# A change to a kernel

A Trainium2 kernel in Tile for eight cores. Each change is traced through the code before it is run; then its result is given, and at the end why.

## The inputs

From the reference program:

~~~python
kernel_name = 'mk_decoder_preln_d1_seqx_r8_f31f26'
~~~

The reference program's inputs, by name, type and shape, before any split over the cores:

~~~text
x: bfloat16 [16, 128, 128]
ctx_512: bfloat16 [16, 128, 64]
L0_attn_A_log: bfloat16 [128, 16]
L0_attn_D_param: bfloat16 [128]
L0_attn_Wd: bfloat16 [128, 128]
L0_attn_bd: bfloat16 [128]
L0_attn_WB: bfloat16 [128, 16]
L0_attn_bB: bfloat16 [16]
L0_attn_WC: bfloat16 [128, 16]
L0_attn_bC: bfloat16 [16]
L0_attn_Wr: bfloat16 [128, 4]
L0_attn_br: bfloat16 [4]
L0_attn_up_w: bfloat16 [4, 128, 512]
L0_attn_up_b: bfloat16 [4, 512]
L0_attn_down_w: bfloat16 [4, 512, 128]
L0_attn_down_b: bfloat16 [4, 128]
L0_attn_ln_w: bfloat16 [128]
L0_attn_ln_b: bfloat16 [128]
L0_xattn_Wq: bfloat16 [128, 128]
L0_xattn_bq: bfloat16 [128]
L0_xattn_Wk: bfloat16 [64, 128]
L0_xattn_bk: bfloat16 [128]
L0_xattn_Wv: bfloat16 [64, 128]
L0_xattn_bv: bfloat16 [128]
L0_ffn_wg: bfloat16 [128, 8]
L0_ffn_fc1_w: bfloat16 [8, 512, 128]
L0_ffn_fc1_b: bfloat16 [8, 512]
L0_ffn_fc2_w: bfloat16 [8, 512, 128]
L0_ffn_fc2_b: bfloat16 [8, 128]
L0_ffn_ln_gamma: bfloat16 [128]
L0_ffn_ln_beta: bfloat16 [128]
~~~

## The kernel

This version passes the check below. Lines that stand in the diff are not repeated here, as marked.

~~~python
import ml_dtypes
import numpy as np
from concourse import dve_ops, mybir
from concourse.kernels.custom_comms.mesh import tile_mesh_allgather_device
import concourse.bass as bass
F32 = mybir.dt.float32
BF = mybir.dt.bfloat16
F16 = mybir.dt.float16
I32 = mybir.dt.int32
U32 = mybir.dt.uint32
A = mybir.AluOpType
AF = mybir.ActivationFunctionType
X = mybir.AxisListType.X
CORES = ("core_a", "core_b", "hbm")
# ... lines 15 to 20 stand in the diff
def kernel(tc, ins, outs):
    nc = tc.nc
    v, act, pool, pe, sp = nc.vector, nc.scalar, nc.gpsimd, nc.tensor, nc.sync
    def P(name):
# ... lines 25 to 31 stand in the diff
    for r in range(8):
        before[r, :, :r] = 1.0
    before_d = nc.inline_tensor(before, "before")
    iota_d = nc.inline_tensor(np.tile(np.arange(8, dtype=np.float32), (128, 1)), "iota8")
# ... lines 36 to 43 stand in the diff
            n_big[0] += 1
            return pbig.tile(shape, dt, tag="big", name=f"big{n_big[0]}")
        def small(shape, dt=F32):
            n_big[0] += 1
            return psm.tile(shape, dt, tag="sm", name=f"sm{n_big[0]}")
        def load(name, shape, ap, eng, dt=BF):
# ... lines 50 to 219 stand in the diff
                    v.tensor_tensor(out=h[b][:, :, t : t + 1], in0=aa[b][:, :, t : t + 1], in1=h[b][:, :, t - 1 : t], op=A.mult)
                    v.tensor_tensor(out=h[b][:, :, t : t + 1], in0=h[b][:, :, t : t + 1], in1=bt[b][:, :, t : t + 1], op=A.add)
                    src = h[b]
                else:
# ... lines 224 to 235 stand in the diff
                pe.transpose(tp[:64, b, :], ctx[:, b, :], kbf[:])
            pe.transpose(tp[:, 2, :], wq[:], kbf[:])
            ctxT = w.tile([64, NB, 128], BF, name="ctxT")
            wqT = w.tile([128, 128], BF, name="wqT")
            act.copy(ctxT[:], tp[:64, 0:NB, :])
            act.copy(wqT[:], tp[:, 2, :])
            kp = small([128, NB, 128])
            pe.matmul(kp[:].rearrange("p b k -> p (b k)"), wkk[:], ctxT[:].rearrange("p b k -> p (b k)"), start=True, stop=True)
            kT = w.tile([128, NB, 128], F16, name="kT")
            bk32 = w.tile([D, 1], F32, name="bk32")
            pool.tensor_copy(bk32[:], bkc[:])
            act.activation(kT[:], kp[:], AF.Identity, bias=bk32[:])
            mp = small([128, NB, 128])
            pe.matmul(mp[:].rearrange("p b k -> p (b k)"), wqT[:], kT[:].rearrange("p b k -> p (b k)"), start=True, stop=True)
# ... lines 250 to 298 stand in the diff
            act.activation(hid[:], p[:], AF.Silu)
# ... lines 300 to 308 stand in the diff
            v.max_index(ix[:], m8[:], lg[b][:])
            ixf = wk.tile([T, 1], F32, name="ixf")
            v.tensor_copy(ixf[:], ix[:, 0:1])
            nd = wk.tile([T, E1], F32, name="nd")
            v.tensor_scalar(out=nd[:], in0=lg[b][:, 0:E1], scalar1=m8[:, 0:1], scalar2=None, op0=A.subtract)
            pr = wk.tile([T, E1], F32, name="pr")
            pool.tensor_tensor(out=pr[:], in0=econst[:, 0:E1], in1=nd[:], op=A.pow)
            sm = wk.tile([T, 1], F32, name="smx")
            v.reduce_sum(out=sm[:], in_=pr[:], axis=X)
# ... lines 318 to 326 stand in the diff
            acc = ss
            for e in range(E1):
                nacc = wk.tile([T, D], F32, name=f"acc{e % 2}")
                v.scalar_tensor_tensor(out=nacc[:], in0=yo[:, e, :], scalar=g[:, e : e + 1], in1=acc[:], op0=A.mult, op1=A.add)
                acc = nacc
            mv = mean_var("ln1", acc[:])
            rs = rstd_pool("ln1", mv)
            t = wk.tile([T, D], F32, name="lt")
            v.scalar_tensor_tensor(out=t[:], in0=acc[:], scalar=mv[:, 0:1], in1=lnw[:], op0=A.subtract, op1=A.mult)
            x1 = wk.tile([T, D], F32, name="x1")
            v.scalar_tensor_tensor(out=x1[:], in0=t[:], scalar=rs[:], in1=x0b[:, b, :], op0=A.mult, op1=A.add)
            return x1
        def norm_T(name, src):
            mv = mean_var(name, src[:])
            rs = rstd_pool(name, mv)
            n = wk.tile([T, D], F16, name=f"n_{name}")
            v.tensor_scalar(out=n[:], in0=src[:], scalar1=mv[:, 0:1], scalar2=rs[:], op0=A.subtract, op1=A.mult)
            p = small([128, T], F16)
            pe.transpose(p[:], n[:], id16)
            nT = wk.tile([128, T], F16, name=f"nT_{name}")
            v.tensor_copy(nT[:], p[:])
            return n, nT
# ... lines 349 to 363 stand in the diff
            o = small([T, 132])
            pe.matmul(o[:, 0:129], pT[:], vaug[:, b, 0:129], start=True, stop=True)
            rc = wk.tile([T, 1], F32, name="rc")
            v.reciprocal(rc[:], o[:, 128:129])
            x2 = wk.tile([T, D], F32, name="x2")
            v.scalar_tensor_tensor(out=x2[:], in0=o[:, 0:128], scalar=rc[:], in1=x1[:], op0=A.mult, op1=A.add)
            return x2
        mk = w.tile([T, NB, 16], F16, name="mk")
        gt = w.tile([T, NB, 16], F32, name="gt")
        def route2(b, nT):
            lp = small([T, E2])
            pe.matmul(lp[:], nT[:], wg[:], start=True, stop=True)
            l8 = wk.tile([T, 8], F32, name="l8")
            v.tensor_copy(l8[:], lp[:])
            m8 = wk.tile([T, 8], F32, name="m82")
            ix = wk.tile([T, 8], U32, name="ix2")
            v.max(out=m8[:], in_=l8[:])
            v.max_index(ix[:], m8[:], l8[:])
            ixf = wk.tile([T, 2], F32, name="ixf2")
            v.tensor_copy(ixf[:], ix[:, 0:2])
            for k in range(2):
                v.tensor_scalar(out=mk[:, b, 8 * k : 8 * k + 8], in0=iota[:], scalar1=ixf[:, k : k + 1], scalar2=None, op0=A.is_equal)
            d = wk.tile([T, 1], F32, name="d2")
            v.tensor_tensor(out=d[:], in0=m8[:, 1:2], in1=m8[:, 0:1], op=A.subtract)
            r = wk.tile([T, 2], F32, name="r2")
            pool.tensor_tensor(out=r[:, 1:2], in0=econst[:, 0:1], in1=d[:], op=A.pow)
            g = wk.tile([T, 2], F32, name="gg2")
            v.tensor_scalar(out=g[:, 0:1], in0=r[:, 1:2], scalar1=1.0, scalar2=None, op0=A.add)
            v.reciprocal(g[:, 0:1], g[:, 0:1])
            v.tensor_tensor(out=g[:, 1:2], in0=g[:, 0:1], in1=r[:, 1:2], op=A.mult)
# ... lines 394 to 408 stand in the diff
        def capacity():
            ct = small([128, 3, 16])
            pe.matmul(ct[:, 2, :], one16, mk[:, 0, :], start=True, stop=False)
            pe.matmul(ct[:, 2, :], one16, mk[:, 1, :], start=False, stop=True)
            mine = w.tile([128, 16], F32, name="cnt_mine")
            v.tensor_copy(mine[:], ct[:, 2, :])
            pe.matmul(ct[:, 0, :], tri16, mk[:, 0, :], start=True, stop=True)
            pe.matmul(ct[:, 1, :], one16, mk[:, 0, :], start=True, stop=False)
            pe.matmul(ct[:, 1, :], tri16, mk[:, 1, :], start=False, stop=True)
            cum = w.tile([128, 2, 16], F32, name="cum")
            v.tensor_copy(cum[:], ct[:, 0:2, :])
            tile_mesh_allgather_device(tc, cnt_all[:], mine[:], "R p f -> S p R f", replica_groups=GROUPS)
            pm = w.tile([128, 8, 16], F32, name="pm")
            v.tensor_tensor(out=pm[:], in0=cnt_all[:], in1=bef[:].unsqueeze(2).to_broadcast([128, 8, 16]), op=A.mult)
            base = w.tile([128, 16], F32, name="base")
            v.reduce_sum(out=base[:], in_=pm[:].rearrange("p r j -> p j r"), axis=X)
            tot = w.tile([128, 8], F32, name="tot")
            v.reduce_sum(out=tot[:], in_=cnt_all[:, :, 0:8].rearrange("p r j -> p j r"), axis=X)
            v.tensor_tensor(out=base[:, 8:16], in0=base[:, 8:16], in1=tot[:], op=A.add)
            v.tensor_tensor(out=cum[:], in0=cum[:], in1=base[:].unsqueeze(1).to_broadcast([128, 2, 16]), op=A.add)
            v.scalar_tensor_tensor(out=cum[:], in0=cum[:], scalar=CAP + 0.5, in1=gt[:], op0=A.is_le, op1=A.mult)
            v.tensor_tensor(out=gfin[:], in0=cum[:, :, 0:8], in1=cum[:, :, 8:16], op=A.add)
# ... lines 431 to 441 stand in the diff
            v.scalar_tensor_tensor(out=t[:], in0=acc[:], scalar=mv[:, 0:1], in1=gam[:], op0=A.subtract, op1=A.mult)
            o = w.tile([T, D], BF, name=f"o{b}")
            v.scalar_tensor_tensor(out=o[:], in0=t[:], scalar=rs[:], in1=x2b[:], op0=A.mult, op1=A.add)
# ... lines 445 to 480 stand in the diff
~~~

## The check

Each version is built for the chip and then run in the instruction-level simulator with its race detector on. The run must end, and the outputs must be finite and agree with the reference within bounds. A version can fail by a data race, a semaphore race, a deadlock, NaN or inf, wrong values, a read of memory that it has not written, or a refusal by the build. The simulator fills memory that was never written with NaN and refuses most reads of bytes that still belong to an earlier tile. Tile gives a tile its slot at its first write; tiles of one tag take their slots in the order in which the code first writes them, while other ready work may be reordered; a deadlock over slots is found when the kernel is built. The race detector takes semaphore waits and drains, with what follows from them, as order. Queue order serves between TensorE's matmuls and transposes, except in the row-tile case below; on another engine it does not order a compute instruction's write after an earlier compute instruction's read, whatever the distance. It also counts as data races, when nothing orders them, two engines on one PSUM bank and 32-partition quadrant, reads included; two matmuls from different row tiles of one tiling mode into one bank and quadrant; and two Pool instructions in which different Q7 cores both read or both write the same 16 partitions, the cores being counted from each operand's start partition. A wait on an engine's compute instruction covers its earlier compute instructions. Most reads of SBUF or PSUM bytes last written under another tensor's name are refused, padding included.

## Change 1, to the kernel above

~~~diff
--- before.py
+++ after.py
@@ -15,6 +15,7 @@
 NB, T, D, S = 2, 128, 128, 16
 E1, E2, C = 4, 8, 4
 CAP = 640.0
+WARM = 14
 GROUPS = [list(range(8))]
 def input_shard_spec():
     return {"x": (CORES, None, None), "ctx_512": (CORES, None, None)}
@@ -25,7 +26,7 @@
         return ins[name].ap() if hasattr(ins[name], "ap") and callable(ins[name].ap) else ins[name][:]
     eye = np.eye(128)
     tri = np.triu(np.ones((128, 128)))
-    c16 = np.concatenate([eye, tri, np.ones((128, 128))], 1).astype(np.float16)
+    c16 = np.concatenate([eye, tri, np.ones((128, 128)), np.eye(128, 1) @ np.ones((1, 128))], 1).astype(np.float16)
     c16_d = nc.inline_tensor(c16, "c16")
     cbf_d = nc.inline_tensor(eye.astype(ml_dtypes.bfloat16), "cbf")
     before = np.zeros((8, 128, 8), np.float32)
@@ -36,8 +37,8 @@
     with (
         tc.sbuf_pool(name="w", bufs=1) as w,
         tc.sbuf_pool(name="wk", bufs=2) as wk,
-        tc.psum_pool(name="big", bufs=3) as pbig,
-        tc.psum_pool(name="sm", bufs=2) as psm,
+        tc.psum_pool(name="big", bufs=2) as pbig,
+        tc.psum_pool(name="sm", bufs=4) as psm,
     ):
         n_big = [0]
         def big(shape, dt=F32):
@@ -50,170 +51,187 @@
             t = w.tile(shape, dt, name=name)
             eng.dma_start(out=t[:], in_=ap)
             return t
+        def padded(name, shape):
+            t = w.tile(shape, BF, name=name)
+            pool.memset(t[:], 0.0)
+            return t
         def bc(ap, n=128):
             return ap[:].unsqueeze(0).to_broadcast([n, ap.shape[0]])
-        x_tok = load("x_tok", [T, NB, D], P("x").rearrange("b t d -> t b d"), sp)
-        k16 = load("k16", [128, 384], c16_d[:, :], act, F16)
+        warm = w.tile([128, 512], F16, name="warm")
+        v.memset(warm[:], 0.0)
+        eps5 = w.tile([128, 1], F32, name="eps5")
+        v.memset(eps5[:], 1e-5)
+        nc.scalar.preload_act_table_set("natural_log_exp_and_others")
+        x_tok = w.tile([T, NB, D], BF, name="x_tok")
+        for b in range(NB):
+            sp.dma_start(out=x_tok[:, b, :], in_=P("x")[b])
+        k16 = load("k16", [128, 512], c16_d[:, :], act, F16)
+        alog = load("alog", [D, S], P("L0_attn_A_log")[:, :], act)
+        wbc = padded("wbc", [D, 128])
+        bbc = padded("bbc", [128, 1])
         wd = load("wd", [D, D], P("L0_attn_Wd")[:, :], sp)
-        wb = load("wb", [D, S], P("L0_attn_WB")[:, :], act)
-        wc = load("wc", [D, S], P("L0_attn_WC")[:, :], sp)
-        alog = load("alog", [D, S], P("L0_attn_A_log")[:, :], act)
-        bd = load("bd", [D, 1], P("L0_attn_bd").unsqueeze(1), sp)
-        bBr = load("bBr", [1, S], P("L0_attn_bB").unsqueeze(0), sp)
-        bCr = load("bCr", [1, S], P("L0_attn_bC").unsqueeze(0), sp)
+        sp.dma_start(out=wbc[:, 0:S], in_=P("L0_attn_WB")[:, :])
+        act.dma_start(out=wbc[:, S : 2 * S], in_=P("L0_attn_WC")[:, :])
+        bd = load("bd", [D, 1], P("L0_attn_bd").unsqueeze(1), act)
+        sp.dma_start(out=bbc[0:S, :], in_=P("L0_attn_bB").unsqueeze(1))
+        sp.dma_start(out=bbc[S : 2 * S, :], in_=P("L0_attn_bC").unsqueeze(1))
         dcol = load("dcol", [D, 1], P("L0_attn_D_param").unsqueeze(1), sp)
         dbc = load("dbc", [128, D], bc(P("L0_attn_D_param")), sp)
         kbf = load("kbf", [128, 128], cbf_d[:, :], sp)
+        upb = padded("upb", [128, 128])
+        sp.dma_start(out=upb[:, 0:16].rearrange("p (e c) -> p e c", c=C), in_=P("L0_attn_up_b").rearrange("e (p c) -> p e c", c=C))
+        wr = load("wr", [D, E1], P("L0_attn_Wr")[:, :], sp)
+        brb = load("brb", [128, E1], bc(P("L0_attn_br")), sp)
+        up = load("up", [D, E1, 512], P("L0_attn_up_w").rearrange("e d f -> d e f"), sp)
+        dn = load("dn", [128, E1, C, D], P("L0_attn_down_w").rearrange("e (p c) d -> p e c d", c=C), sp)
+        dnb = padded("dnb", [128, E1, D])
+        sp.dma_start(out=dnb[0:1, :, :], in_=P("L0_attn_down_b").unsqueeze(0))
         ctx = load("ctx", [128, NB, 64], P("ctx_512").rearrange("b k d -> k b d"), sp)
         wq = load("wq", [D, D], P("L0_xattn_Wq")[:, :], sp)
         wkk = load("wkk", [64, D], P("L0_xattn_Wk")[:, :], sp)
         wv = load("wv", [64, D], P("L0_xattn_Wv")[:, :], sp)
         bqc = load("bqc", [D, 1], P("L0_xattn_bq").unsqueeze(1), sp)
         bkc = load("bkc", [D, 1], P("L0_xattn_bk").unsqueeze(1), sp)
-        bvr = load("bvr", [1, D], P("L0_xattn_bv").unsqueeze(0), sp)
-        wr = load("wr", [D, E1], P("L0_attn_Wr")[:, :], sp)
-        brr = load("brr", [1, E1], P("L0_attn_br").unsqueeze(0), sp)
-        upb = load("upb", [128, E1, C], P("L0_attn_up_b").rearrange("e (p c) -> p e c", c=C), sp)
-        up = load("up", [D, E1, 512], P("L0_attn_up_w").rearrange("e d f -> d e f"), sp)
-        dn = load("dn", [128, E1, C, D], P("L0_attn_down_w").rearrange("e (p c) d -> p e c d", c=C), sp)
-        dnb = load("dnb", [1, E1, D], P("L0_attn_down_b").unsqueeze(0), sp)
+        bvr = padded("bvr", [128, D])
+        sp.dma_start(out=bvr[0:1, :], in_=P("L0_xattn_bv").unsqueeze(0))
         lnw = load("lnw", [128, D], bc(P("L0_attn_ln_w")), sp)
         lnb = load("lnb", [128, D], bc(P("L0_attn_ln_b")), sp)
         fc1 = load("fc1", [128, E2, C, D], P("L0_ffn_fc1_w").rearrange("e (p c) d -> p e c d", c=C), sp)
-        f1b = load("f1b", [128, E2, C], P("L0_ffn_fc1_b").rearrange("e (p c) -> p e c", c=C), sp)
+        f1b = padded("f1b", [128, 128])
+        sp.dma_start(out=f1b[:, 0:32].rearrange("p (e c) -> p e c", c=C), in_=P("L0_ffn_fc1_b").rearrange("e (p c) -> p e c", c=C))
         fc2 = load("fc2", [128, E2, C, D], P("L0_ffn_fc2_w").rearrange("e (p c) d -> p e c d", c=C), sp)
-        f2b = load("f2b", [1, E2, D], P("L0_ffn_fc2_b").unsqueeze(0), sp)
+        f2b = padded("f2b", [128, E2, D])
+        sp.dma_start(out=f2b[0:1, :, :], in_=P("L0_ffn_fc2_b").unsqueeze(0))
         wg = load("wg", [D, E2], P("L0_ffn_wg")[:, :], sp)
         gam = load("gam", [128, D], bc(P("L0_ffn_ln_gamma")), sp)
         bet = load("bet", [128, D], bc(P("L0_ffn_ln_beta")), sp)
         iota = load("iota", [128, 8], iota_d[:, :], sp, F32)
-        pid = pool.partition_id()
-        bef = w.tile([128, 8], F32, name="bef")
-        pool.dma_start(out=bef[:], in_=before_d[bass.ds(pid, 1), :, :].rearrange("o p r -> (o p) r"))
-        id16, tri16, one16 = k16[:, 0:128], k16[:, 128:256], k16[:, 256:384]
-        onerow = one16[0:1, :]
-        eye32 = w.tile([128, 128], F32, name="eye32")
-        pool.tensor_copy(eye32[:], id16)
-        wr32 = w.tile([128, E1], F32, name="wr32")
-        pool.tensor_copy(wr32[:], wr[:])
-        br32 = w.tile([1, E1], F32, name="br32")
-        pool.tensor_copy(br32[:], brr[:])
-        one32 = w.tile([1, 128], F32, name="one32")
-        pool.memset(one32[:], 1.0)
-        eps5 = w.tile([128, 1], F32, name="eps5")
-        pool.memset(eps5[:], 1e-5)
-        nhalf = w.tile([128, 2], F32, name="nhalf")
-        pool.memset(nhalf[:], -0.5)
-        econst = w.tile([128, 8], F32, name="econst")
-        pool.memset(econst[:], float(np.e))
+        id16, tri16, one16, sel0 = (k16[:, 128 * i : 128 * i + 128] for i in range(4))
         def mean_var(name, src):
             st = wk.tile([128, 6], F32, name=f"st_{name}")
             mv = wk.tile([128, 2], F32, name=f"mv_{name}")
             v.bn_stats(out=st[:], in_=src)
             v.bn_aggr(out=mv[:], in_=st[:])
             return mv
+        def rstd_act(name, mv):
+            rs = wk.tile([128, 1], F32, name=f"rs_{name}")
+            act.activation(rs[:], mv[:, 1:2], AF.Ln, bias=eps5[:])
+            act.activation(rs[:], rs[:], AF.Exp, scale=-0.5)
+            return rs
         def rstd_pool(name, mv):
             ve = wk.tile([128, 1], F32, name=f"ve_{name}")
             rs = wk.tile([128, 1], F32, name=f"rs_{name}")
             v.tensor_scalar(out=ve[:], in0=mv[:, 1:2], scalar1=1e-5, scalar2=None, op0=A.add)
             pool.tensor_tensor(out=rs[:], in0=ve[:], in1=nhalf[:, 0:1], op=A.pow)
             return rs
-        st0 = w.tile([128, NB, 6], F32, name="st0")
-        mv0 = w.tile([128, NB, 2], F32, name="mv0")
-        for b in range(NB):
-            v.bn_stats(out=st0[:, b, :], in_=x_tok[:, b, :])
-            v.bn_aggr(out=mv0[:, b, :], in_=st0[:, b, :])
-        rs0 = w.tile([128, NB], F32, name="rs0")
-        act.activation(rs0[:], mv0[:, :, 1], AF.Ln, bias=eps5[:])
-        act.activation(rs0[:], rs0[:], AF.Exp, scale=-0.5)
-        xn = w.tile([128, NB, D], F16, name="xn")
-        for b in range(NB):
-            v.tensor_scalar(out=xn[:, b, :], in0=x_tok[:, b, :], scalar1=mv0[:, b, 0:1], scalar2=rs0[:, b : b + 1], op0=A.subtract, op1=A.mult)
-        xn32 = w.tile([128, NB, D], F32, name="xn32")
-        for b in range(NB):
-            pool.tensor_scalar(out=xn32[:, b, :], in0=x_tok[:, b, :], scalar1=mv0[:, b, 0:1], scalar2=rs0[:, b : b + 1], op0=A.subtract, op1=A.mult)
-        xT_p = small([128, NB, T], F16)
-        for b in range(NB):
-            pe.transpose(xT_p[:, b, :], xn[:, b, :], id16)
-        xnT = w.tile([128, NB, T], F16, name="xnT")
-        v.tensor_copy(xnT[:], xT_p[:])
-        z = small([128, NB, T])
-        pe.matmul(z[:].rearrange("p b t -> p (b t)"), wd[:], xnT[:].rearrange("p b t -> p (b t)"), start=True, stop=True)
+        wp = big([128, 2, 512])
+        for i in range(WARM):
+            pe.matmul(wp[:, 0, :], warm[:, 0:128], warm[:], start=i == 0, stop=i == WARM - 1)
+        nhalf = w.tile([128, 1], F32, name="nhalf")
+        econst = w.tile([128, 8], F32, name="econst")
+        expA = w.tile([D, S], F16, name="expA")
+        act.activation(expA[:], alog[:], AF.Exp)
         bd32 = w.tile([D, 1], F32, name="bd32")
         pool.tensor_copy(bd32[:], bd[:])
-        za = w.tile([128, NB, T], F32, name="za")
-        zr = w.tile([128, NB, T], F32, name="zr")
-        act.activation(za[:], z[:], AF.Abs, bias=bd32[:])
-        v.tensor_scalar(out=zr[:], in0=z[:], scalar1=bd32[:], scalar2=0.0, op0=A.add, op1=A.max)
-        act.activation(za[:], za[:], AF.Exp, scale=-1.0)
-        act.activation(za[:], za[:], AF.Ln, bias=1.0)
+        bbc32 = w.tile([128, 1], F32, name="bbc32")
+        pool.tensor_copy(bbc32[:], bbc[:])
+        dgA = w.tile([128, S, 128], F16, name="dgA")
+        HS = 8
+        def lay(s0):
+            pool.tensor_tensor(out=dgA[:, s0 : s0 + HS, :], in0=id16.unsqueeze(1).to_broadcast([128, HS, 128]),
+                               in1=expA[:, s0 : s0 + HS].unsqueeze(2).to_broadcast([128, HS, 128]), op=A.mult)
+        lay(0)
+        xn = w.tile([128, NB, D], F16, name="xn")
+        xnT = w.tile([128, NB, T], F16, name="xnT")
         dl = w.tile([128, NB, T], F16, name="dl")
-        v.tensor_tensor(out=dl[:], in0=za[:], in1=zr[:], op=A.add)
-        aneg = w.tile([D, S], F32, name="aneg")
-        act.activation(aneg[:], alog[:], AF.Exp)
-        pool.tensor_scalar(out=aneg[:], in0=aneg[:], scalar1=-1.0, scalar2=0.0, op0=A.mult, op1=A.add)
-        dgA = w.tile([128, S, 128], F16, name="dgA")
-        for s in range(S):
-            v.tensor_scalar(out=dgA[:, s, :], in0=id16, scalar1=aneg[:, s : s + 1], scalar2=None, op0=A.mult)
-        xnD = w.tile([128, NB, D], F32, name="xnD")
-        x0b = w.tile([128, NB, D], F32, name="x0b")
+        BT = w.tile([128, NB, T], F16, name="BT")
+        mvs, rss = [], []
         for b in range(NB):
-            pool.tensor_tensor(out=xnD[:, b, :], in0=xn32[:, b, :], in1=dbc[:], op=A.mult)
-            pool.tensor_tensor(out=x0b[:, b, :], in0=x_tok[:, b, :], in1=lnb[:], op=A.add)
-        x32_p = small([128, NB, T])
-        for b in range(NB):
-            pe.transpose(x32_p[:, b, :], xn32[:, b, :], eye32[:])
-        xnT32 = w.tile([128, NB, T], F32, name="xnT32")
-        act.copy(xnT32[:], x32_p[:])
-        dcol32 = w.tile([D, 1], F32, name="dcol32")
-        pool.tensor_copy(dcol32[:], dcol[:])
+            mv = mean_var("ln0", x_tok[:, b, :])
+            rs = rstd_act("ln0", mv)
+            mvs.append(mv)
+            rss.append(rs)
+            v.tensor_scalar(out=xn[:, b, :], in0=x_tok[:, b, :], scalar1=mv[:, 0:1], scalar2=rs[:], op0=A.subtract, op1=A.mult)
+            xT_p = small([128, T], F16)
+            pe.transpose(xT_p[:], xn[:, b, :], id16)
+            v.tensor_copy(xnT[:, b, :], xT_p[:])
+            z = small([128, 2, T])
+            pe.matmul(z[:, 0, :], wd[:], xnT[:, b, :], start=True, stop=True)
+            pe.matmul(z[:, 1, :], wbc[:], xnT[:, b, :], start=True, stop=True)
+            za = wk.tile([128, T], F32, name="za")
+            zr = wk.tile([128, T], F32, name="zr")
+            act.activation(za[:], z[:, 0, :], AF.Abs, bias=bd32[:])
+            v.tensor_scalar(out=BT[:, b, :], in0=z[:, 1, :], scalar1=bbc32[:], scalar2=None, op0=A.add)
+            v.tensor_scalar(out=zr[:], in0=z[:, 0, :], scalar1=bd32[:], scalar2=0.0, op0=A.add, op1=A.max)
+            act.activation(za[:], za[:], AF.Exp, scale=-1.0)
+            act.activation(za[:], za[:], AF.Ln, bias=1.0)
+            v.tensor_tensor(out=dl[:, b, :], in0=za[:], in1=zr[:], op=A.add)
+            if b == 0:
+                lay(HS)
         h = [w.tile([128, S, T], F16, name=f"h{b}") for b in range(NB)]
         hc = [w.tile([128, S, T], F16, name=f"hc{b}") for b in range(NB)]
         aa = [w.tile([128, S, T], F16, name=f"aa{b}") for b in range(NB)]
         bt = [w.tile([128, S, T], F16, name=f"bt{b}") for b in range(NB)]
         csb = [w.tile([128, S, T], F16, name=f"csb{b}") for b in range(NB)]
         bsb = [w.tile([128, S, T], F16, name=f"bsb{b}") for b in range(NB)]
-        HS = 8
-        def project(dst, wt, brow, b, s0):
+        def spread(b, r0):
             p = big([128, HS, T])
-            for q in range(HS // 4):
-                s1 = s0 + 4 * q
-                pe.matmul(p[:, 4 * q : 4 * q + 4, :], onerow, brow[0:1, s1 : s1 + 4].unsqueeze(2).to_broadcast([1, 4, T]), start=True, stop=False)
-                for j in range(4):
-                    pe.matmul(p[:, 4 * q + j, :], wt[:, s1 + j : s1 + j + 1].to_broadcast([128, 128]), xnT[:, b, :], start=False, stop=j == 3)
-            act.copy(dst[:, s0 : s0 + HS, :], p[:])
-        def scan_front(b, s0):
+            for j in range(HS):
+                pe.matmul(p[:, j, :], id16[:, r0 + j : r0 + j + 1].to_broadcast([128, 128]), BT[:, b, :], start=True, stop=True)
+            return p
+        def front_a(b, s0):
             hs = slice(s0, s0 + HS)
-            project(bsb[b], wb, bBr, b, s0)
             p = big([128, HS, T])
             for j in range(HS):
                 pe.matmul(p[:, j, :], dgA[:, s0 + j, :], dl[:, b, :], start=True, stop=True)
-            act.activation(aa[b][:, hs, :], p[:], AF.Exp)
+            act.activation(aa[b][:, hs, :], p[:], AF.Exp, scale=-1.0)
             pool.memset(aa[b][:, hs, 0:1], 0.0)
-            u = bt[b]
-            v.tensor_tensor(out=u[:, hs, :], in0=bsb[b][:, hs, :], in1=dl[:, b : b + 1, :].to_broadcast([128, HS, T]), op=A.mult)
-            v.tensor_scalar(out=u[:, hs, :], in0=u[:, hs, :], scalar1=2.0, scalar2=-2.0, op0=A.min, op1=A.max)
-            v.tensor_tensor(out=u[:, hs, :], in0=u[:, hs, :], in1=xnT[:, b : b + 1, :].to_broadcast([128, HS, T]), op=A.mult)
-            project(csb[b], wc, bCr, b, s0)
-        def scan_back(b, s0, g):
+        def front_b(b, s0, ueng, xeng):
+            hs = slice(s0, s0 + HS)
+            p = spread(b, s0)
+            u = bt[b][:, hs, :]
+            if b == 0 and s0 == 0:
+                src = p[:]
+            else:
+                act.copy(bsb[b][:, hs, :], p[:])
+                src = bsb[b][:, hs, :]
+            ueng.tensor_tensor(out=u, in0=src, in1=dl[:, b : b + 1, :].to_broadcast([128, HS, T]), op=A.mult)
+            v.tensor_scalar(out=u, in0=u, scalar1=2.0, scalar2=-2.0, op0=A.min, op1=A.max)
+            xeng.tensor_tensor(out=u, in0=u, in1=xnT[:, b : b + 1, :].to_broadcast([128, HS, T]), op=A.mult)
+        def front_c(b, s0):
+            act.copy(csb[b][:, s0 : s0 + HS, :], spread(b, S + s0)[:])
+        def scan_back(b, s0, g, ceng):
             hs = slice(s0, s0 + HS)
             v.tensor_tensor_scan(
                 out=h[b][:, hs, :].rearrange("p s t -> p (s t)"), data0=aa[b][:, hs, :].rearrange("p s t -> p (s t)"),
                 data1=bt[b][:, hs, :].rearrange("p s t -> p (s t)"), initial=0.0, op0=A.mult, op1=A.add)
-            v.tensor_tensor(out=hc[b][:, hs, :], in0=h[b][:, hs, :], in1=csb[b][:, hs, :], op=A.mult)
             for j in range(s0, s0 + HS):
                 pe.matmul(g[:], h[b][:, j, :], h[b][:, j, :], start=j == 0, stop=j == S - 1)
+            ceng.tensor_tensor(out=hc[b][:, hs, :], in0=h[b][:, hs, :], in1=csb[b][:, hs, :], op=A.mult)
         def clip_check(b, g):
             junk = wk.tile([128, 128], F32, name="gjunk")
             dg = wk.tile([128, 1], F32, name="gdiag")
             v.custom_op(dve_ops.TENSOR_TENSOR_REDUCE_MULT_MAX, out=junk[:], in0=g[:], in1=id16, s0=0.0, s1=1.0, accum_out=dg[:])
             fl = wk.tile([128, 1], F16, name="gflag")
             v.tensor_scalar(out=fl[:], in0=dg[:], scalar1=9900.0, scalar2=None, op0=A.is_ge)
-            cp = small([1, 1])
-            pe.matmul(cp[:], fl[:], one16[:, 0:1], start=True, stop=True)
+            cp = small([128, 1])
+            pe.matmul(cp[:], one16, fl[:], start=True, stop=True)
             ci = wk.tile([1, 1], I32, name="gcnt")
-            v.tensor_copy(ci[:], cp[:])
+            v.tensor_copy(ci[:], cp[0:1, :])
             return v.value_load(ci[0:1, 0:1])
+        ssT = [w.tile([128, T], F16, name=f"ssT{b}") for b in range(NB)]
+        ssT32 = [w.tile([128, T], F32, name=f"ssTf{b}") for b in range(NB)]
+        ss = [w.tile([T, D], F32, name=f"ss{b}") for b in range(NB)]
+        def ssm_out(b):
+            yT = small([128, T])
+            for s in range(S):
+                pe.matmul(yT[:], id16, hc[b][:, s, :], start=s == 0, stop=s == S - 1)
+            v.scalar_tensor_tensor(out=ssT[b][:], in0=xnT32[:, b, :], scalar=dcol32[:], in1=yT[:], op0=A.mult, op1=A.add)
+            v.scalar_tensor_tensor(out=ssT32[b][:], in0=xnT32[:, b, :], scalar=dcol32[:], in1=yT[:], op0=A.mult, op1=A.add)
+            y = small([T, 128])
+            for s in range(S):
+                pe.matmul(y[:], hc[b][:, s, :], id16, start=s == 0, stop=s == S - 1)
+            v.tensor_tensor(out=ss[b][:], in0=xnD[:, b, :], in1=y[:], op=A.add)
         def clip_redo(b):
             for t in range(T):
                 if t:
@@ -224,12 +242,19 @@
                     src = bt[b]
                 v.tensor_scalar(out=h[b][:, :, t : t + 1], in0=src[:, :, t : t + 1], scalar1=100.0, scalar2=-100.0, op0=A.min, op1=A.max)
             v.tensor_tensor(out=hc[b][:], in0=h[b][:], in1=csb[b][:], op=A.mult)
-        upbT = w.tile([16, 128], BF, name="upbT")
-        f1bT = w.tile([32, 128], BF, name="f1bT")
+            v.scalar_tensor_tensor(out=ssT32[b][:], in0=xnT32[:, b, :], scalar=dcol32[:], in1=hc[b][:, 0, :], op0=A.mult, op1=A.add)
+            for s in range(1, S):
+                v.tensor_tensor(out=ssT32[b][:], in0=ssT32[b][:], in1=hc[b][:, s, :], op=A.add)
+            v.tensor_copy(ssT[b][:], ssT32[b][:])
+            for i in range(4):
+                for j in range(4):
+                    v.transpose(out=ss[b][32 * i : 32 * i + 32, 32 * j : 32 * j + 32], in_=ssT32[b][32 * j : 32 * j + 32, 32 * i : 32 * i + 32])
+        upbT = w.tile([128, 128], BF, name="upbT")
+        f1bT = w.tile([128, 128], BF, name="f1bT")
         f1T = w.tile([128, E2, C, 128], BF, name="f1T")
         vaug = w.tile([128, NB, 132], F16, name="vaug")
         m16 = w.tile([128, NB, 128], F16, name="m16")
-        sb16 = w.tile([1, NB, 128], F16, name="sb16")
+        sb16 = w.tile([128, NB, 128], F16, name="sb16")
         def prep_attention():
             tp = small([128, 4, 128], BF)
             for b in range(NB):
@@ -250,49 +275,36 @@
             act.copy(m16[:], mp[:])
             sp_ = small([1, NB, 128])
             pe.matmul(sp_[:].rearrange("p b k -> p (b k)"), bqc[:], kT[:].rearrange("p b k -> p (b k)"), start=True, stop=True)
-            act.copy(sb16[:], sp_[:])
+            pool.memset(sb16[:], 0.0)
+            act.copy(sb16[0:1, :, :], sp_[:])
             vp = small([128, NB, 128])
             for b in range(NB):
                 pe.matmul(vp[:, b, :], ctxT[:, b, :], wv[:], start=True, stop=False)
-                pe.matmul(vp[:, b, :], onerow, bvr[:], start=False, stop=True)
+                pe.matmul(vp[:, b, :], sel0, bvr[:], start=False, stop=True)
             act.copy(vaug[:, :, 0:128], vp[:])
             pool.memset(vaug[:, :, 128:129], 1.0)
         def prep_up():
             tp = small([128, 128], BF)
-            pe.transpose(tp[:16, :], upb[:].rearrange("p e c -> p (e c)"), kbf[:])
-            act.copy(upbT[:], tp[:16, :])
+            pe.transpose(tp[:], upb[:], kbf[:])
+            act.copy(upbT[:], tp[:])
         def prep_ffn():
             tp = small([128, 128], BF)
-            pe.transpose(tp[:32, :], f1b[:].rearrange("p e c -> p (e c)"), kbf[:])
-            act.copy(f1bT[:], tp[:32, :])
+            pe.transpose(tp[:], f1b[:], kbf[:])
+            act.copy(f1bT[:], tp[:])
             for q in range(2):
                 p = big([128, 16, 128], BF)
                 for j in range(16):
                     e, c = divmod(16 * q + j, C)
                     pe.transpose(p[:, j, :], fc1[:, e, c, :], kbf[:])
                 act.copy(f1T[:, 4 * q : 4 * q + 4, :, :].rearrange("p e c h -> p (e c) h"), p[:])
-        def ssm_out(b):
-            yT = small([128, T])
-            for s in range(S):
-                pe.matmul(yT[:], id16, hc[b][:, s, :], start=s == 0, stop=s == S - 1)
-            ssT = wk.tile([128, T], F16, name="ssT")
-            ssT32 = wk.tile([128, T], F32, name="ssT32")
-            v.scalar_tensor_tensor(out=ssT32[:], in0=xnT32[:, b, :], scalar=dcol32[:], in1=yT[:], op0=A.mult, op1=A.add)
-            v.tensor_copy(ssT[:], ssT32[:])
-            y = small([T, 128])
-            for s in range(S):
-                pe.matmul(y[:], hc[b][:, s, :], id16, start=s == 0, stop=s == S - 1)
-            ss = wk.tile([T, D], F32, name="ss")
-            v.tensor_tensor(out=ss[:], in0=xnD[:, b, :], in1=y[:], op=A.add)
-            return ssT, ssT32, ss
         lg = [w.tile([T, 8], F32, name=f"lg{b}") for b in range(NB)]
         for b in range(NB):
             pool.memset(lg[b][:], -1e30)
-        def hidden(wT, bT, nrow, eyeT, xT, e0, name):
+        def hidden(wT, bT, xT, e0, name):
             p = big([128, 2, C, T])
             for i in range(2):
                 e = e0 + i
-                pe.matmul(p[:, i, :, :], bT[:], eyeT[:nrow, e * C : e * C + C].unsqueeze(2).to_broadcast([nrow, C, T]), start=True, stop=False)
+                pe.matmul(p[:, i, :, :], bT[:], kbf[:, e * C : e * C + C].unsqueeze(2).to_broadcast([128, C, T]), start=True, stop=False)
                 for c in range(C):
                     pe.matmul(p[:, i, c, :], wT(e, c), xT[:], start=False, stop=c == C - 1)
             hid = wk.tile([128, 2, C, T], F16, name=name)
@@ -300,9 +312,8 @@
             return hid
         def moe1(b, ssT, ssT32, ss):
             lp = small([T, E1])
-            pe.matmul(lp[:], ssT32[:], wr32[:], start=True, stop=False)
-            pe.matmul(lp[:], one32[:], br32[:], start=False, stop=True)
-            v.tensor_copy(lg[b][:, 0:E1], lp[:])
+            pe.matmul(lp[:], ssT32[:], wr32[:], start=True, stop=True)
+            v.tensor_tensor(out=lg[b][:, 0:E1], in0=lp[:], in1=brb[:], op=A.add)
             m8 = wk.tile([T, 8], F32, name="m8")
             ix = wk.tile([T, 8], U32, name="ix")
             v.max(out=m8[:], in_=lg[b][:])
@@ -318,9 +329,9 @@
             v.reciprocal(sm[:], sm[:])
             g = wk.tile([T, E1], F32, name="g1")
             v.tensor_scalar(out=g[:], in0=iota[:, 0:E1], scalar1=ixf[:], scalar2=sm[:], op0=A.is_equal, op1=A.mult)
-            hids = [hidden(lambda e, c: up[:, e, c::C], upbT, 16, kbf, ssT, e0, "hid") for e0 in range(0, E1, 2)]
+            hids = [hidden(lambda e, c: up[:, e, c::C], upbT, ssT, e0, "hid") for e0 in range(0, E1, 2)]
             yo = small([T, E1, D])
-            pe.matmul(yo[:].rearrange("t e d -> t (e d)"), onerow, dnb[:].rearrange("o e d -> o (e d)"), start=True, stop=False)
+            pe.matmul(yo[:].rearrange("t e d -> t (e d)"), sel0, dnb[:].rearrange("o e d -> o (e d)"), start=True, stop=False)
             for e in range(E1):
                 for c in range(C):
                     pe.matmul(yo[:, e, :], hids[e // 2][:, e % 2, c, :], dn[:, e, c, :], start=False, stop=e == E1 - 1 and c == C - 1)
@@ -349,15 +360,15 @@
         def xattn(b, x1):
             _, nT = norm_T("ln2", x1)
             s = small([T, 128])
-            pe.matmul(s[:], nT[:], m16[:, b, :], start=True, stop=False)
-            pe.matmul(s[:], onerow, sb16[:, b, :], start=False, stop=True)
+            pe.matmul(s[:], sel0, sb16[:, b, :], start=True, stop=False)
+            pe.matmul(s[:], nT[:], m16[:, b, :], start=False, stop=True)
             mx = wk.tile([T, 1], F32, name="mx")
             v.reduce_max(out=mx[:], in_=s[:], axis=X)
             dm = wk.tile([T, T], F16, name="dm")
             v.tensor_scalar(out=dm[:], in0=id16, scalar1=mx[:], scalar2=-1.0, op0=A.mult, op1=A.mult)
             sT = small([128, T])
-            pe.matmul(sT[:], m16[:, b, :], nT[:], start=True, stop=False)
-            pe.matmul(sT[:], sb16[:, b, :], onerow, start=False, stop=False)
+            pe.matmul(sT[:], sb16[:, b, :], sel0, start=True, stop=False)
+            pe.matmul(sT[:], m16[:, b, :], nT[:], start=False, stop=False)
             pe.matmul(sT[:], one16, dm[:], start=False, stop=True)
             pT = wk.tile([128, T], F16, name="pT")
             act.activation(pT[:], sT[:], AF.Exp)
@@ -394,15 +405,15 @@
             for k in range(2):
                 v.tensor_scalar(out=gt[:, b, 8 * k : 8 * k + 8], in0=mk[:, b, 8 * k : 8 * k + 8], scalar1=g[:, k : k + 1], scalar2=None, op0=A.mult)
         def ffn_experts(b, nT):
-            yo = big([T, E2, D])
+            yo = [small([T, 4, D]) for _ in range(2)]
             for hf in range(2):
-                pe.matmul(yo[:, 4 * hf : 4 * hf + 4, :], onerow, f2b[:, 4 * hf : 4 * hf + 4, :], start=True, stop=False)
+                pe.matmul(yo[hf][:], sel0, f2b[:, 4 * hf : 4 * hf + 4, :], start=True, stop=False)
             for e0 in range(0, E2, 2):
-                hid = hidden(lambda e, c: f1T[:, e, c, :], f1bT, 32, kbf, nT, e0, "hid2")
+                hid = hidden(lambda e, c: f1T[:, e, c, :], f1bT, nT, e0, "hid2")
                 for i in range(2):
                     e = e0 + i
                     for c in range(C):
-                        pe.matmul(yo[:, e, :], hid[:, i, c, :], fc2[:, e, c, :], start=False, stop=e % 4 == 3 and c == C - 1)
+                        pe.matmul(yo[e // 4][:, e % 4, :], hid[:, i, c, :], fc2[:, e, c, :], start=False, stop=e % 4 == 3 and c == C - 1)
             return yo
         cnt_all = w.tile([128, 8, 16], F32, name="cnt_all")
         gfin = w.tile([T, NB, 8], F32, name="gfin")
@@ -431,11 +442,13 @@
         def finish(b, x2, n, yo):
             x2b = wk.tile([T, D], F32, name="x2b")
             pool.tensor_tensor(out=x2b[:], in0=x2[:], in1=bet[:], op=A.add)
-            acc = n
+            part = [n, zero]
             for e in range(E2):
-                nacc = wk.tile([T, D], F32, name=f"facc{e % 2}")
-                v.scalar_tensor_tensor(out=nacc[:], in0=yo[:, e, :], scalar=gfin[:, b, e : e + 1], in1=acc[:], op0=A.mult, op1=A.add)
-                acc = nacc
+                nacc = wk.tile([T, D], F32, name=f"facc{e % 4}")
+                v.scalar_tensor_tensor(out=nacc[:], in0=yo[e // 4][:, e % 4, :], scalar=gfin[:, b, e : e + 1], in1=part[e % 2][:], op0=A.mult, op1=A.add)
+                part[e % 2] = nacc
+            acc = wk.tile([T, D], F32, name="facc")
+            v.tensor_tensor(out=acc[:], in0=part[0][:], in1=part[1][:], op=A.add)
             mv = mean_var("ln4", acc[:])
             rs = rstd_pool("ln4", mv)
             t = wk.tile([T, D], F32, name="ft")
@@ -445,36 +458,71 @@
             ev = w.tile([T, 8, D], BF, name=f"ev{b}")
             tile_mesh_allgather_device(tc, ev[:], o[:], "R p f -> S p R f", replica_groups=GROUPS)
             sp.dma_start(out=outs[0].rearrange("(r b) t d -> b t r d", b=NB)[b], in_=ev[:])
-        def scan(b):
-            for s0 in range(0, S, HS):
-                scan_front(b, s0)
-            g = small([T, T])
-            for s0 in range(0, S, HS):
-                scan_back(b, s0, g)
-            return g
-        g = scan(0)
+        front_b(0, 0, v, v)
+        front_a(0, 0)
+        front_b(0, HS, v, pool)
+        front_a(0, HS)
+        g = small([T, T])
+        scan_back(0, 0, g, v)
+        front_c(0, 0)
+        front_c(0, HS)
+        pool.memset(nhalf[:], -0.5)
+        pool.memset(econst[:], float(np.e))
+        eye32 = w.tile([128, 128], F32, name="eye32")
+        pool.tensor_copy(eye32[:], id16)
+        dcol32 = w.tile([D, 1], F32, name="dcol32")
+        pool.tensor_copy(dcol32[:], dcol[:])
+        xn32 = w.tile([128, NB, D], F32, name="xn32")
+        xnD = w.tile([128, NB, D], F32, name="xnD")
+        x0b = w.tile([128, NB, D], F32, name="x0b")
+        x32_p = small([128, NB, T])
+        xnT32 = w.tile([128, NB, T], F32, name="xnT32")
+        for b in range(NB):
+            v.tensor_scalar(out=xn32[:, b, :], in0=x_tok[:, b, :], scalar1=mvs[b][:, 0:1], scalar2=rss[b][:], op0=A.subtract, op1=A.mult)
+            pe.transpose(x32_p[:, b, :], xn32[:, b, :], eye32[:])
+            pool.tensor_tensor(out=xnD[:, b, :], in0=xn32[:, b, :], in1=dbc[:], op=A.mult)
+        act.copy(xnT32[:], x32_p[:])
+        scan_back(0, HS, g, v)
+        front_b(1, 0, v, pool)
+        front_a(1, 0)
+        front_b(1, HS, v, pool)
+        front_a(1, HS)
+        ssm_out(0)
+        flag = clip_check(0, g)
+        front_c(1, 0)
+        front_c(1, HS)
+        wr32 = w.tile([128, E1], F32, name="wr32")
+        pool.tensor_copy(wr32[:], wr[:])
+        for b in range(NB):
+            pool.memset(lg[b][:], -1e30)
+            pool.tensor_tensor(out=x0b[:, b, :], in0=x_tok[:, b, :], in1=lnb[:], op=A.add)
+        zero = w.tile([T, D], F16, name="zero")
+        pool.memset(zero[:], 0.0)
         prep_up()
         prep_attention()
         prep_ffn()
-        flag = clip_check(0, g)
+        pid = pool.partition_id()
+        bef = w.tile([128, 8], F32, name="bef")
+        pool.dma_start(out=bef[:], in_=before_d[bass.ds(pid, 1), :, :].rearrange("o p r -> (o p) r"))
         with tc.If(flag > 0):
             clip_redo(0)
-        g = scan(1)
-        ssT, ssT32, ss = ssm_out(0)
-        x1_0 = moe1(0, ssT, ssT32, ss)
-        x2_0 = xattn(0, x1_0)
+        g = small([T, T])
+        scan_back(1, 0, g, pool)
+        scan_back(1, HS, g, v)
+        ssm_out(1)
         flag = clip_check(1, g)
+        x1_0 = moe1(0, ssT[0], ssT32[0], ss[0])
         with tc.If(flag > 0):
             clip_redo(1)
-        ssT, ssT32, ss = ssm_out(1)
-        x1_1 = moe1(1, ssT, ssT32, ss)
-        x2_1 = xattn(1, x1_1)
+        x1_1 = moe1(1, ssT[1], ssT32[1], ss[1])
+        x2_0 = xattn(0, x1_0)
         n0, n0T = norm_T("ln3", x2_0)
         route2(0, n0T)
-        yo0 = ffn_experts(0, n0T)
+        x2_1 = xattn(1, x1_1)
         n1, n1T = norm_T("ln3", x2_1)
         route2(1, n1T)
         capacity()
+        yo0 = ffn_experts(0, n0T)
         yo1 = ffn_experts(1, n1T)
         finish(0, x2_0, n0, yo0)
         finish(1, x2_1, n1, yo1)
~~~

### Trace

1. Hunks in order.
   - Header: adds `WARM = 14`.
   - Constants: `c16` gains a fourth 128-column block.
   - Pools: `big` goes from 3 to 2 buffers, `sm` from 2 to 4.
   - Front: loads and `padded` tiles, warm matmuls, act-side rstd, per-batch `z`, `BT`, `dgA` by Pool, split fronts, `ssm_out` moved to `w` tiles.
   - `clip_redo` rebuilds `ssT32`, `ssT`, `ss`.
   - Bias rows become 128-row operands with `sel0`.
   - `moe1` adds `brb`; `hidden` loses `nrow`.
   - `xattn` starts groups with the bias matmul.
   - `ffn_experts` uses two `sm` tiles; `finish` uses two partial sums.
   - The main order is rewritten.

2. PSUM space. `big` tiles are [128, 2, 512] F32, [128, 8, 128] F32, [128, 2, 4, 128] F32 and [128, 16, 128] BF, each 4096 bytes, two banks; 2 × 2 = 4 banks. The largest `sm` tile is [128, 4, 128] F32, 2048 bytes, one bank; 4 banks. The sum is 8 of 8.

3. Can the `sm` slots jam? `g` is first written in `scan_back(0, 0, g, v)` and stays live to `clip_check(0, g)`. Meanwhile come `x32_p`, `yT`, `y`, one slot each, freed by `act.copy(xnT32[:], x32_p[:])` and the Vector reads; at most 4. At the end `ct` is freed by two copies in `capacity`. Then `yo0` takes two slots and `yo1` two, and `hidden` needs only `big`. `finish` allocates no `sm` tile. Four holders in four slots, and nothing asks for a fifth.

4. `big` slots: `wp` is written by 14 matmuls into `wp[:, 0, :]` and never read, so it is released after the last one. Each later `p` is drained by one act or Vector read before the tile two later needs the slot. No tile is held across `hidden` now, since `yo` left this tag; the cut to 2 suits that.

5. `wk` rotation, 2 buffers. `mv_ln0` and `rs_ln0` have two tiles each, kept in `mvs`, `rss` until `xn32`; no third is made, as later names are `ln1`, `ln2`, `ln3`, `ln4`. `x1_0`, `x1_1`; `x2_0`, `x2_1`; `n0`, `n1`; `n0T`, `n1T`: two each. In `finish`, `facc{e % 4}`: e=0 facc0, e=2 facc2, e=4 facc0 again, e=7 facc3; only the latest of each chain is live, and `facc` is its own tag. `hids` holds two `hid` tiles, equal to the buffers; the next `moe1` waits for matmuls that need nothing from it.

6. Projection values. `wbc` holds WB in columns 0..15 and WC in 16..31, zeros after. `z[:, 1, :]` has row r = projection r; `BT` adds `bbc32`, the copy of `bbc`, whose rows 0..15 and 16..31 are DMA'd after the memset. `spread(b, r0)`: lhsT[k, m] = id[k, r0+j], so out[m, t] = BT[r0+j, t]. `front_b` uses 0..15, `front_c` uses `S + s0`, 16..31. Correct for j=0, a middle j and j=7.

7. Sign of A: `dgA` is now id × `expA`, positive, and `front_a` has `scale=-1.0`. F16 rounding falls once, as before. `lay(0)` and `lay(HS)` cover s=0..7 and 8..15, and both precede the fronts in code.

8. Is `bsb[0][:, 0:8]` read unwritten? The branch `src = p[:]` skips its copy, and only `src` is read; `clip_redo` reads `aa`, `bt`, `h`, `csb` and others, but not `bsb`. One PSUM input per Vector instruction holds. Pool never gets PSUM: `ueng` is `v` in every call, and `xeng=pool` reads SBUF `u` and `xnT`.

9. Accumulating `g` stays open from `scan_back(0, 0)` to `scan_back(0, HS)` while other matmuls with start run. The Trainium skill's PSUM page states that a first matmul clears bits over its own bank and quadrants only, and two live tiles do not share a bank here. The partial sum survives; j runs 0..15 with start at 0, stop at 15.

10. `z`'s two matmuls both start in one bank, but each is complete in itself; clearing bits leaves data. ACT reads `z[:, 0, :]` for Abs while Vector reads `z[:, 1, :]`: a collision if concurrent. Tile's bank tracker serializes two engines on one bank of one tensor, so this is ordered.

11. Bias operands. `sel0` has ones in row 0 only, so `sel0`ᵀ × `dnb` gives row 0 on each t; `bvr`, `f2b`, `sb16` alike. Rows 1..127 were zeroed by Pool memsets before the DMA or `act.copy(sb16[0:1, :, :], sp_[:])`, so no NaN enters. `hidden`: `bT[eC+c, p]` is chosen by `kbf[:, e*C : e*C + C]`; the highest index is 31, in f1b's 32 filled columns. In `sT`, `sb16` as stationary gives the key bias on rows. `k16` is [128, 512], matching `c16`.

12. `vp` mixes K=64 and K=128 matmuls in a bank. Both begin at row 0 and the heights belong to different tiling modes, and the Trainium skill says matmuls start and complete in program order; no row-tile pair of one mode arises.

13. New names before reads. `eps5` is memset by Vector ahead of `rstd_act`. `nhalf`, `econst`, `wr32`, `zero`, `bef` are written before `moe1`, `finish`, `capacity` in code. `xnT32`, `xnD`, `dcol32` precede `ssm_out(0)`. `lg` is memset twice on Pool, both from partition 0, so the same cores and values. `onerow`, `one32`, `br32`, `brr` have no remaining use in printed lines.

14. `clip_redo` comes after `ssm_out` and so must also refresh its results: it sums `hc` into `ssT32`, copies to `ssT`, and moves block (j, i) to (i, j) of `ss` with 32×32 transposes. That equals `xnD + y`, since xnD is xn32 × D. The Vector transposes have one SBUF input and aligned quadrants. Whether the builder's `transpose` takes F32, and whether `preload_act_table_set` is accepted, is not decided by printed lines.

15. `finish`: even experts on `n`, odd on `zero`, then summed; `yo[e // 4][:, e % 4, :]` matches where `ffn_experts` writes. `capacity()` before `yo0` needs `mk`, `gt`, both written by the two `route2` calls.

16. Weighing: no step ended in a fault. The riskiest new access is the shared-bank read of `z` by ACT and Vector, closed by Tile's bank tracking; next come the four held `yo` slots, closed by `finish` needing no `sm` tile. What remains open is builder acceptance of two calls. The version is expected to pass.

Verdict before the run: it passes the check (chance of passing: 77 in 100).

### Result

The version read memory that it had not written, or went out of bounds.

~~~text
concourse.bass_interp.WorkerFailure: Worker process crashed during simulation: 1 (exit code 1), 2 (exit code 1), 3 (exit code 1), 4 (exit code 1), 5 (exit code 1), 6 (exit code 1), 7 (exit code 1), 8 (exit code 1)
Worker 1 raised RuntimeError: Attempt to read data for sbuf tensor csb0_269 (id: 69) accessed memory that's uninitialized
(The other workers' errors are in this exception's `raised`, and on stderr.)
~~~

## Trying a fix

The message names `csb0_269`, the tile `csb[0]`; id 69 is its own label. The text names no partition or column. Only `act.copy(csb[b][:, s0 : s0 + HS, :], spread(b, S + s0)[:])` in `front_c` writes that tile. The rewritten main order calls `scan_back(0, 0, g, v)` before `front_c(0, 0)`, and the Vector multiply inside `scan_back` reads `csb[b][:, hs, :]`, indices 0 to 7, into `hc[0]`. With no earlier write in code, Tile has no write for the read to wait on. Before the change, `scan_front` called `project(csb[b], wc, bCr, b, s0)` ahead of every `scan_back`. A repair must write indices 0 to 7 first. Swapping the two calls does this and keeps the split fronts. The other calls are sound: `front_c(0, HS)` precedes `scan_back(0, HS, g, v)`, and both batch 1 copies precede both batch 1 scans.

~~~diff
--- before.py
+++ after.py
@@ -464,6 +464,6 @@
         front_a(0, HS)
         g = small([T, T])
+        front_c(0, 0)
         scan_back(0, 0, g, v)
-        front_c(0, 0)
         front_c(0, HS)
         pool.memset(nhalf[:], -0.5)
~~~

The copy now stands before the multiply, so Tile makes Vector wait for it. `spread` takes one `big` tile, drained by that copy alone, and reads `BT`, written earlier; `g` is still first written in `scan_back`, so the 8 banks and four `sm` slots are unchanged. The main risk is a second fault hidden by this early stop, such as a race or a wrong value in the many rewritten parts. Those traced above appear sound, so passing is likely. Chance of passing: 83 in 100.

The patched version passed the check.

The pass confirms that the order of these two calls was the fault and that no second one hid behind it in the check; the patched version was not run on a chip. The patch cures the fault: Vector's multiply now waits for the copy it needs. It keeps all of the change except the order of these two calls. By the code, `front_c(0, 0)` could also stand further up, for instance right after `front_b(0, 0, v, v)`; that was not run.

## Why change 1 failed

The deciding rule is that Tile takes its dependencies from the code's order: a read with no earlier write waits for nothing, and a later copy becomes a write after that read. Before the change, the old `scan` ran every `scan_front` of a batch ahead of any `scan_back`. A chip would be harmed (not run): the product would use whatever bytes SBUF held, and `ssm_out(0)` sums `hc[0]` into the result.

The trace in hindsight. Step 13 asked whether new names are written before they are read, but `csb` is an old name whose write had moved, and its list (`eps5`, `nhalf`, `xnT32`, `lg` and others) leaves it out. Step 8 came closest: it tested `bsb[0]` for an unwritten read, and mentioned `csb` only as something `clip_redo` reads. Step 6 checked which `BT` rows `front_c` selects, not when it runs. Step 3 quoted the very call `scan_back(0, 0, g, v)`, but only to count PSUM slots.

The unchecked assumption was that splitting `scan_front` into `front_a`, `front_b` and `front_c` kept every producer ahead of `scan_back`. Reading the main sequence down to its sixth call, with the operands of `scan_back` beside it, would have shown `in1=csb[b][:, hs, :]` without a writer. Step 16 instead ranked `z` and the `yo` slots as the main risks.

To carry over. When a helper that fills several buffers is split and its parts are reordered, list every operand of each consumer and find its writer earlier in the new call sequence. A write issued later in the code gives the earlier read nothing to wait for.
